# A change to a kernel

A Trainium2 kernel in raw Bass. Each change is traced through the code before it is run; then its result is given, and at the end why.

## The inputs

From the reference program:

~~~python
kernel_name = 'mk_rec_standalone_d1_rec_r8_160dc5'
~~~

The reference program's inputs, by name, type and shape:

~~~text
r_items: int32 [512, 50]
r_inputs: int32 [512, 50]
r_alias_inputs: int32 [512, 50]
L0_rec_item_features: float32 [12501, 128]
L0_rec_adj_row: int32 [150000]
L0_rec_adj_col: int32 [150000]
L0_rec_adj_val: float32 [150000]
L0_rec_emb: float32 [12501, 128]
L0_rec_w_1: float32 [256, 128]
L0_rec_w_2: float32 [128, 1]
L0_rec_glu1_w: float32 [128, 128]
L0_rec_glu1_b: float32 [128]
L0_rec_glu2_w: float32 [128, 128]
~~~

## The kernel

This version passes the check below. Parts that the changes do not touch are left out, as marked.

~~~python
from contextlib import ExitStack
import concourse.bass as bass
from concourse import mybir
ALU = mybir.AluOpType
ACT = mybir.ActivationFunctionType
AX_X = mybir.AxisListType.X
F32 = mybir.dt.float32
BF16 = mybir.dt.bfloat16
I32 = mybir.dt.int32
P = 128
W_K = 12.0
EPS = 1e-12
LAYERS = 2
def ge(eng, sem, value):
    if isinstance(value, int) and value <= 0:
        return
    eng.wait_ge(sem, value)
def recommender_program(nc, items, inputs, alias, features, adj_row, adj_col, adj_val, emb,
                        w_1, w_2, glu1_w, glu1_b, glu2_w, out):
    B, L = items.shape
    N, D = emb.shape
    E = adj_row.shape[0]
    BT = B // P
    BUCKET = 256
    NB = -(-N // BUCKET)
    ROWS = NB * BUCKET
# ... lines 27 to 40 stand in the diff
    REM = N - (NS - 1) * 512
    TW = -(-NT // 3)
    with ExitStack() as ctx:
        def sb(name, shape, dt=F32):
# ... lines 45 to 51 stand in the diff
        big = sb("big", [P, ROWS])
        ring = sb("ring", [P, 2 * L * D])
        at = [0]
        def carve(base, words, dt=F32):
            v = base[:, at[0]:at[0] + words]
            at[0] += words
            return v if dt == F32 else v.bitcast(dt)
        e_row = carve(big, ECOLS, I32)
# ... lines 60 to 80 stand in the diff
        xT = carve(big, 2 * LG * P).rearrange("p (s n) -> p s n", s=2)
        ysum = carve(big, 2 * LG * P).rearrange("p (s n) -> p s n", s=2)
        nh2 = carve(big, 2 * LG * P).rearrange("p (s n) -> p s n", s=2)
        dmask = carve(big, 2 * LG * P).rearrange("p (s l n) -> p s l n", s=2, l=LG)
        hsT = carve(big, P)
        bias2 = carve(big, P)
        beta = carve(big, L)
        sess = carve(big, 4 * D).rearrange("p (s d) -> p s d", s=4)
        selT = carve(big, P)
        junk = carve(big, D)
# ... lines 91 to 129 stand in the diff
        it_f = sb("it_f", [P, BT, L])
        it_n = sb("it_n", [P, BT, L])
        al_f = sb("al_f", [P, BT, L])
        mask = sb("mask", [P, BT, L])
# ... lines 134 to 137 left out
        sidi = sb("sidi", [P, L, BT], I32)
# ... lines 139 to 152 left out
        bank = [ctx.enter_context(nc.psum_tensor(f"bank{i}", [P, 512], F32)) for i in range(8)]
        def octv(b):
            return bank[b][:, 0:NB * C].rearrange("p (b t) -> p b t", t=C)
        s_edge = sem("s_edge")
        s_sess = sem("s_sess")
        s_wts = sem("s_wts")
        s_cst = sem("s_cst")
        s_gate = sem("s_gate")
# ... lines 161 to 178 stand in the diff
        s_S = sem("s_S")
        s_mm = sem("s_mm")
        s_acc = sem("s_acc")
        s_t1 = sem("s_t1")
# ... lines 183 to 228 left out
        assert NB % GRP == 0
        emb_full = N // P
        emb_rest = N - emb_full * P
        tab = [t.rearrange("(g p) d -> p g d", p=P) for t in (table1, combined)]
# ... lines 233 to 239 stand in the diff
            for n, (dst, src) in enumerate(((e_row, adj_row), (e_col, adj_col), (e_val, adj_val))):
                sp.dma_start(dst[:, 0:COLS], src[0:COLS * P].rearrange("(p t) -> p t", t=COLS)).then_inc(s_edge, 16)
# ... lines 242 to 253 stand in the diff
                a, b = 2 * GRP * r, 2 * GRP * (r + 1)
                sp.dma_start(tab[0][:, a:b, :], big_rows[:, a:b, :]).then_inc(s_t1w, 16)
            sp.wait_ge(s_t1w, 16 * (NB // GRP))
            sp.dma_start(big_rows[:, 0:emb_full, :],
                         emb[0:emb_full * P, :].rearrange("(g p) d -> p g d", p=P)).then_inc(s_eld, 16)
            sp.wait_ge(s_fz, 1)
            sp.dma_start(big_rows[0:emb_rest, emb_full, :], emb[emb_full * P:N, :]).then_inc(s_eld, 16)
            sp.wait_ge(s_fz, 2)
            sp.dma_start(feat_rows[0:emb_rest, emb_full, :], features[emb_full * P:N, :]).then_inc(s_fld, 16)
            sp.dma_start(feat_rows[:, 0:emb_full, :],
                         features[0:emb_full * P, :].rearrange("(g p) d -> p g d", p=P)).then_inc(s_fld, 16)
            for r in range(NB // GRP):
                sp.wait_ge(s_cmb, GRP * (r + 1))
                a, b = 2 * GRP * r, 2 * GRP * (r + 1)
                sp.dma_start(tab[1][:, a:b, :], big_rows[:, a:b, :]).then_inc(s_cw, 16)
            for bt in range(BT):
                for q in range(-(-NS // 2)):
                    m = (-(-NS // 2)) * bt + q
                    sp.wait_ge(s_sca, m + 1)
                    if 2 * q + 1 < NS:
                        sp.wait_ge(s_scv, (NS // 2) * bt + q + 1)
                    a, b = 1024 * q, min(1024 * q + 1024, N)
                    sp.dma_start(out[bt * P:(bt + 1) * P, a:b], ostage[:, m % 4, 0:b - a]).then_inc(s_out[m % 4], 16)
            total = (-(-NS // 2)) * BT
            for i in range(4):
                sp.wait_ge(s_out[i], 16 * ((total - i + 3) // 4))
        @block.gpsimd
        def _(pool):
            pool.memset(acc[:, :], 0.0).then_inc(s_cst, 1)
            pool.memset(gate[:, :], 0.0).then_inc(s_gate, 1)
# ... lines 284 to 293 stand in the diff
            pool.iota(iota_l[:, :], [[1, L]], base=0, channel_multiplier=0,
# ... lines 295 to 301 stand in the diff
                               pattern=[[1, P]], channel_multiplier=-1).then_inc(s_cst, 1)
            def opened(n, waits):
                pool.wait_ge(s_gate, n + 1)
# ... lines 305 to 323 stand in the diff
                    pool.indirect_dma_start(msg[:, s, :], None, source,
                                            bass.IndirectOffsetOnAxis(cring[:, s:s + 1], 0)).then_inc(s_g[s], 16)
            for layer, source in enumerate((emb, table1)):
                if layer:
                    pool.wait_ge(s_t1w, 16 * (NB // GRP))
                for c in range(2):
                    gather_step(layer, source, c, c)
                with pool.Fori(1, NST // 2) as i:
                    for h in range(2):
                        gather_step(layer, source, 2 * i + h, h)
            pool.wait_ge(s_cw, 16 * (NB // GRP))
            pool.wait_ge(s_sid, 1)
            for bt in range(BT):
# ... lines 337 to 339 left out
                for l in range(L):
                    pool.indirect_dma_start(seq[:, half, l, :], None, combined,
                                            bass.IndirectOffsetOnAxis(sidi[:, l, bt:bt + 1], 0)
                                            ).then_inc(s_sq[half * NG + l // LG], 16)
        @block.scalar
        def _(act):
            for dst, src in ((it_i, items), (al_i, alias), (in_i, inputs)):
                act.dma_start(dst[:, :, :], src.rearrange("(b p) l -> p b l", p=P)).then_inc(s_sess, 16)
            act.dma_start(w1a[:, :], w_1[0:D, :]).then_inc(s_wts, 16)
            act.dma_start(w1b[:, :], w_1[D:2 * D, :]).then_inc(s_wts, 16)
            act.dma_start(w2c[:, :], w_2).then_inc(s_wts, 16)
            act.dma_start(g1[:, :], glu1_w).then_inc(s_wts, 16)
# ... lines 352 to 367 stand in the diff
            for g in range(NB):
                act.wait_ge(s_g2r, g + 1)
                for q in range(2):
                    ge(act, s_ssq, 2 * g + q - 1)
                    act.activation(sqj[:, q, :], acc[:, (2 * g + q) * D:(2 * g + q + 1) * D], ACT.Square,
                                   scale=1.0 / (LAYERS + 1), accum_out=ssq[:, 2 * g + q:2 * g + q + 1]).then_inc(s_ssq, 1)
# ... lines 374 to 376 left out
            for g in range(NB):
                ge(act, s_gnT, g - 1)
                for q in range(2):
                    last = act.activation(gnr[:, g % 2, q, :], acc[:, (2 * g + q) * D:(2 * g + q + 1) * D], ACT.Copy,
                                          scale=ginv2[:, 2 * g + q:2 * g + q + 1])
                last.then_inc(s_gn, 1)
            for bt in range(BT):
                for k in range(NG):
# ... lines 385 to 387 left out
                    act.copy(xT[:, m % 2, 0:w * P], bank[m % 2][:, 0:w * P]).then_inc(s_xc, 1)
# ... lines 389 to 391 left out
                    for j in range(w):
                        l = LG * k + j
                        last = act.activation(nh1[:, l * P:(l + 1) * P], bank[2 + m % 2][:, j * P:(j + 1) * P],
                                              ACT.Tanh, bias=posb[:, L - 1 - l:L - l])
                    last.then_inc(s_th, 1)
                act.wait_ge(s_x, NG * (bt + 1))
                act.copy(hsT[:, :], bank[4][:, 0:P]).then_inc(s_hsc, 1)
# ... lines 399 to 406 left out
                for n in range(0, NS, 2):
# ... lines 408 to 411 left out
                        act.wait_ge(s_out[m % 4], 16 * (m // 4))
                    act.copy(ostage[:, m % 4, 0:w], bank[5][:, 0:w]).then_inc(s_sca, 1)
        @block.vector
        def _(dve):
# ... lines 416 to 422 stand in the diff
                ins.then_inc(s_v, 1)
                dve.wait_ge(s_v, chain[0])
            dve.wait_ge(s_edge, 96)
# ... lines 426 to 459 stand in the diff
            link(dve.tensor_scalar(it_n[:, :, :], it_f[:, :, :], 0.0, float(N), ALU.is_lt, ALU.mult))
            link(dve.tensor_tensor(it_f[:, :, :], it_f[:, :, :], it_n[:, :, :], ALU.add))
            link(dve.tensor_scalar(it_n[:, :, :], it_f[:, :, :], 0.0, float(N - 1), ALU.max, ALU.min))
            link(dve.tensor_scalar(mask[:, :, :], in_i[:, :, :], 0.0, None, ALU.not_equal))
            link(dve.tensor_reduce(mcnt[:, :], mask[:, :, :], AX_X, ALU.add))
# ... lines 465 to 551 stand in the diff
                        dve.tensor_copy(big[:, 2 * D * g:2 * D * (g + 1)], bank[6][:, 0:2 * D]).then_inc(s_t1v, 1)
                    dve.wait_ge(s_t1w, 16 * (NB // GRP))
                    dve.memset(big_rows[:, emb_full, :], 0.0).then_inc(s_fz, 1)
            dve.memset(feat_rows[:, emb_full, :], 0.0).then_inc(s_fz, 1)
            dve.wait_ge(s_eld, 32)
            for g in range(NB):
                cols = slice(2 * D * g, 2 * D * (g + 1))
                dve.wait_ge(s_t2, g + 1)
                dve.tensor_tensor(acc[:, cols], bank[5 + g % 2][:, 0:2 * D], big[:, cols], ALU.add).then_inc(s_g2r, 1)
# ... lines 561 to 563 left out
                dve.scalar_tensor_tensor(big[:, cols], acc[:, cols], 1.0 / (LAYERS + 1), ring[:, cols],
                                         ALU.mult, ALU.add).then_inc(s_cmb, 1)
# ... lines 566 to 570 left out
            dve.tensor_scalar(ginv2[:, :], ginv[:, :], 1.0 / (LAYERS + 1), None, ALU.mult).then_inc(s_gi, 1)
            for g in range(NB):
                dve.wait_ge(s_gnT, g + 1)
                dve.tensor_copy(acc[:, 2 * D * g:2 * D * (g + 1)], bank[5 + g % 2][:, 0:2 * D]).then_inc(s_gnc, 1)
            dve.wait_ge(s_cw, 16 * (NB // GRP))
            for bt in range(BT):
                half = bt % 2
                for k in range(NG):
# ... lines 579 to 581 left out
                    for j in range(w):
                        last = dve.tensor_scalar(dmask[:, m % 2, j, :], ident[:, :],
                                                 maskn[:, bt, LG * k + j:LG * k + j + 1], None, ALU.mult)
                    last.then_inc(s_dm, 1)
                dve.wait_ge(s_p2, bt + 1)
                dve.tensor_scalar(bias2[:, :], bank[7][:, 0:P], b1c[:, 0:1], None, ALU.add).then_inc(s_b2, 1)
                dve.wait_ge(s_b2, bt + 1)
                for k in range(NG):
# ... lines 590 to 593 left out
                    dve.tensor_tensor(ysum[:, m % 2, 0:w * P].rearrange("p (l n) -> p l n", n=P),
                                      bank[5 + m % 2][:, 0:w * P].rearrange("p (l n) -> p l n", n=P),
                                      bias2[:, :].unsqueeze(1).broadcast_to([P, w, P]), ALU.add).then_inc(s_ya, 1)
                dve.wait_ge(s_bt, NG * (bt + 1))
                dve.tensor_tensor(beta[:, :], bank[7][:, 256:256 + L], mask[:, bt, :], ALU.mult).then_inc(s_bm, 1)
                dve.wait_ge(s_bm, bt + 1)
                for l in range(L):
                    if l >= 2:
                        dve.wait_ge(s_v, chain[0] + l - 1)
                        dve.scalar_tensor_tensor(sess[:, l % 4, :], seq[:, half, l, :], beta[:, l:l + 1],
                                                 sess[:, (l - 2) % 4, :], ALU.mult, ALU.add).then_inc(s_v, 1)
                    else:
                        dve.tensor_scalar(sess[:, l, :], seq[:, half, l, :], beta[:, l:l + 1], None,
                                          ALU.mult).then_inc(s_v, 1)
                chain[0] += L
                dve.wait_ge(s_v, chain[0])
                dve.tensor_tensor(junk[:, :], sess[:, (L - 1) % 4, :], sess[:, (L - 2) % 4, :], ALU.add).then_inc(s_ss, 1)
# ... lines 611 to 618 left out
                dve.tensor_scalar(sess[:, 1, :], junk[:, :], rown[:, 3:4], W_K, ALU.mult, ALU.mult).then_inc(s_sn, 1)
                dve.wait_ge(s_sT, bt + 1)
                dve.tensor_copy(selT[:, :], bank[7][:, 384:384 + P]).then_inc(s_sTc, 1)
                for n in range(1, NS, 2):
                    m = (-(-NS // 2)) * bt + n // 2
                    dve.wait_ge(s_sc, NS * bt + n + 1)
                    if m >= 4:
                        dve.wait_ge(s_out[m % 4], 16 * (m // 4))
                    dve.tensor_copy(ostage[:, m % 4, 512:1024], bank[6][:, :]).then_inc(s_scv, 1)
# ... lines 628 to 664 stand in the diff
                    pe.wait_ge(s_g[h * T + u], 16 * ((NST // 2) * layer + it + 1))
                    pe.wait_ge(s_S, j + 1)
                    ge(pe, s_acc, j + 2 - PR)
                    pe.matmul(bank[u % PR][:, 0:BUCKET], msg[:, h * T + u, :], onehot[:, u % SR, :],
                              start=True, stop=True).then_inc(s_mm, 1)
            for layer in range(LAYERS):
                for c in range(2):
                    products(layer, c, 0, c)
                with pe.Fori(1, NST // 2) as i:
                    for h in range(2):
                        products(layer, 2 * i + h, i, h)
                pe.wait_ge(s_acc, NT * (layer + 1) + 1)
                for g in range(NB):
# ... lines 678 to 681 left out
                    for q in range(2):
                        last = pe.transpose(bank[5 + g % 2][:, q * D:(q + 1) * D],
                                            acc[:, (2 * g + q) * D:(2 * g + q + 1) * D], ident[:, :])
                    last.then_inc((s_t1, s_t2)[layer], 1)
            for g in range(NB):
# ... lines 687 to 690 left out
                for q in range(2):
                    last = pe.transpose(bank[5 + g % 2][:, q * D:(q + 1) * D], gnr[:, g % 2, q, :], ident[:, :])
                last.then_inc(s_gnT, 1)
            for bt in range(BT):
# ... lines 695 to 701 left out
                for k in range(NG):
# ... lines 703 to 712 left out
                    for j in range(w):
                        last = pe.transpose(bank[m % 2][:, j * P:(j + 1) * P], seq[:, half, LG * k + j, :], ident[:, :])
                    last.then_inc(s_x, 1)
# ... lines 716 to 722 left out
                def read_out(k):
# ... lines 724 to 729 left out
                    for j in range(w):
                        l = LG * k + j
                        last = pe.matmul(bank[7][:, 256 + l:257 + l], nh2[:, m % 2, j * P:(j + 1) * P], w2c[:, :],
                                         start=True, stop=True)
                    last.then_inc(s_bt, 1)
# ... lines 735 to 749 left out
                pe.transpose(bank[7][:, 384:384 + P], sess[:, 1, :], ident[:, :]).then_inc(s_sT, 1)
# ... lines 751 to 779 left out
~~~

## The check

Each version is built for the chip and then run in the instruction-level simulator with its race detector on. The run must end, and the outputs must be finite and agree with the reference within bounds. A version can fail by a data race, a semaphore race, a deadlock, NaN or inf, wrong values, a read of memory that it has not written, or a refusal by the build. The simulator fills memory that was never written with NaN and refuses most reads of bytes that still belong to an earlier tile. The race detector takes semaphore waits and drains, with what follows from them, as order. Queue order serves between TensorE's matmuls and transposes, except in the row-tile case below; on another engine it does not order a compute instruction's write after an earlier compute instruction's read, whatever the distance. It also counts as data races, when nothing orders them, two engines on one PSUM bank and 32-partition quadrant, reads included; two matmuls from different row tiles of one tiling mode into one bank and quadrant; and two Pool instructions in which different Q7 cores both read or both write the same 16 partitions, the cores being counted from each operand's start partition. A wait on an engine's compute instruction covers its earlier compute instructions. Most reads of SBUF or PSUM bytes last written under another tensor's name are refused, padding included.

## Change 1, to the kernel above

~~~diff
--- before.py
+++ after.py
@@ -27,14 +27,18 @@
     COLS = E // P
     TAIL = E - COLS * P
     C = 8
-    NCH = -(-(COLS + 1) // C)
-    LAST = COLS + 1 - (NCH - 1) * C
-    ECOLS = NCH * C
-    NT = (E + NB * (P - 1)) // P
-    T = 10
+    SG = 10
+    GR = -(-(COLS + 1) // (C * SG))
+    R = 4
+    NK = -(-(SG * C * P + NB * (R - 1)) // (R * P))
+    LC = NK * R
+    ECOLS = (GR * SG + 1) * C
+    T = 20
+    NT = -(-((E + GR * NB * (R - 1) + NB * (P - 1)) // P) // T) * T
     NST = NT // T
+    FAR = float(2 ** 20)
     SR, PR = 10, 5
-    assert NT % T == 0 and NST % 2 == 0 and NCH % 2 == 1 and D == P and 0 < TAIL < P
+    assert NST % 2 == 0 and SG % 2 == 0 and D == P and 0 < TAIL < P and T % SR == 0 and SR % PR == 0
     LG = 4
     NG = -(-L // LG)
     NS = -(-N // 512)
@@ -45,7 +49,7 @@
             return ctx.enter_context(nc.sbuf_tensor(name, shape, dt))
         def sem(name):
             return ctx.enter_context(nc.semaphore(name))
-        slots = nc.dram_tensor("sorted_edges", [P * NT, 4], F32).ap()
+        slots = nc.dram_tensor("sorted_edges", [NT * P // R, 2 * R], F32).ap()
         table1 = nc.dram_tensor("table1", [ROWS, D], F32).ap()
         combined = nc.dram_tensor("combined", [ROWS, D], F32).ap()
         acc = sb("acc", [P, ROWS])
@@ -60,21 +64,30 @@
         e_col = carve(big, ECOLS, I32)
         e_val = carve(big, ECOLS)
         bkt_i = carve(big, ECOLS, I32)
-        pay = carve(big, ECOLS * 4).rearrange("p (t w) -> p t w", w=4)
         bkt = carve(big, ECOLS // 2, BF16)
-        eqm = carve(big, ECOLS // 2, BF16)
-        eqj = carve(big, ECOLS // 2, BF16)
-        eqk = carve(big, ECOLS // 2, BF16)
+        col_f = carve(big, ECOLS)
+        code = carve(big, ECOLS)
+        block_at = carve(big, NK * P)
         assert at[0] <= ROWS
         at[0] = 0
         tile_iota = carve(ring, NT)
         tile_ge = carve(ring, NT // 2, BF16)
+        at_p = carve(ring, 2 * C * P).rearrange("p (h t n) -> p h t n", h=2, t=C)
+        at_c = carve(ring, 2 * C * 2 * LC).rearrange("p (h t w n) -> p h t w n", h=2, t=C, w=2)
+        begun = carve(ring, NK * P)
+        gofs = carve(ring, GR * NB).rearrange("p (g b) -> p g b", g=GR)
+        delta = carve(ring, GR * (NB + 1)).rearrange("p (g b) -> p g b", g=GR)
+        dstep = carve(ring, GR * (NB + 1)).rearrange("p (g b) -> p g b", g=GR)
+        rank = carve(ring, NB * C).rearrange("p (b t) -> p b t", t=C)
+        assert at[0] <= 2 * L * D
+        sorted_rows = big[:, 0:-(-NT // P) * 2 * P].rearrange("p (m s w) -> p m s w", w=2, s=P)
         at[0] = 0
-        meta = carve(ring, NT * 4, F32)
+        m_code = carve(ring, NT, I32)
+        m_lo = carve(ring, NT)
+        m_val = carve(ring, NT)
+        m_col = carve(ring, NT, I32)
         msg = carve(ring, 2 * T * D).rearrange("p (s d) -> p s d", d=D)
         onehot = carve(ring, SR * BUCKET).rearrange("p (s r) -> p s r", r=BUCKET)
-        mring = carve(ring, 2 * T * 4)
-        cring = carve(ring, 2 * T, I32)
         assert at[0] <= 2 * L * D
         at[0] = 0
         nh1 = carve(big, L * P)
@@ -91,39 +104,51 @@
         rown = carve(big, 8)
         assert at[0] <= ROWS
         seq = ring[:, :].rearrange("p (h l d) -> p h l d", h=2, l=L)
-        ostage = sb("ostage", [P, 4, 512 * 2])
+        stage = sb("stage", [P, 4 * 512 * 2])
+        ostage = stage[:, :].rearrange("p (s n) -> p s n", s=4)
         gnr = sb("gnr", [P, 2, 2, D])
         ident = sb("ident", [P, P])
         ones = sb("ones", [P, P])
         onesb = sb("onesb", [P, P], BF16)
         lower = sb("lower", [P, P], BF16)
-        zerob = sb("zerob", [P, P], BF16)
         iota_r = sb("iota_r", [P, BUCKET])
-        iota_b = sb("iota_b", [P, NB])
         iota_bc = sb("iota_bc", [P, NB, C], BF16)
         iota_l = sb("iota_l", [P, L])
-        gate = sb("gate", [P, 2])
-        counts = sb("counts", [P, NB])
+        gate = sb("gate", [P, 3])
         toti = sb("toti", [P, NB], I32)
         toti2 = sb("toti2", [P, NB], I32)
         sqj = sb("sqj", [P, 2, D])
-        rown0 = sb("rown0", [P, 1])
+        prime = sb("prime", [P, 1])
+        tot = sb("tot", [P, NB])
+        gcnt_now = sb("gcnt_now", [P, NB])
         ginv2 = sb("ginv2", [P, 2 * NB])
         ntile = sb("ntile", [P, NB])
         cum = sb("cum", [P, NB])
         start = sb("start", [P, NB])
         junkb = sb("junkb", [P, NB])
+        at[0] = 0
+        counts = [carve(stage, GR * NB, dt).rearrange("p (g b) -> p g b", b=NB) for dt in (F32, I32, I32, F32, F32)]
+        gcnt, gpad_i, gpad_j, gpad, gcum = counts
+        lstart = sb("lstart", [P, GR + 1, NB + 1])
+        lscol = sb("lscol", [NB + 1, GR])
+        dscol = sb("dscol", [NB + 1, GR])
+        dsnow = sb("dsnow", [NB + 1, 1])
+        block_id = sb("block_id", [P, NK])
+        block_to = sb("block_to", [P, NK], I32)
+        iota_p4 = sb("iota_p4", [P, P])
+        iota_c4 = sb("iota_c4", [P, NK, R])
+        moved = sb("moved", [P, LC, 2])
+        mlo = sb("mlo", [P, 2 * T])
+        mval = sb("mval", [P, 2 * T])
+        cring = sb("cring", [P, 2 * T], I32)
         startc = sb("startc", [P, 1])
         tile_off = sb("tile_off", [1, NT], I32)
         base = sb("base", [P, 2, NB])
         oh = sb("oh", [P, 2, NB, C], BF16)
-        rank = sb("rank", [P, NB, C])
         posf = sb("posf", [P, C])
         posi = sb("posi", [P, C], I32)
-        pos_p = sb("pos_p", [P, C], I32)
-        pos_j = sb("pos_j", [P, C], I32)
-        slot_i = sb("slot_i", [P, 2, C], I32)
-        pring = sb("pring", [P, 2, C * 4])
+        place_i = sb("place_i", [P, 2, C], I32)
+        place_f = sb("place_f", [P, 2, 2, C])
         it_i = sb("it_i", [P, BT, L], I32)
         al_i = sb("al_i", [P, BT, L], I32)
         in_i = sb("in_i", [P, BT, L], I32)
@@ -161,18 +186,30 @@
         s_init = sem("s_init")
         s_zero = sem("s_zero")
         s_v = sem("s_v")
-        s_bkt = sem("s_bkt")
-        s_eqm = sem("s_eqm")
-        s_eqs = sem("s_eqs")
-        s_cntv = sem("s_cntv")
-        s_tot = sem("s_tot")
+        s_oh1 = sem("s_oh1")
+        s_h = sem("s_h")
+        s_red = sem("s_red")
+        s_ls = sem("s_ls")
+        s_lc = sem("s_lc")
+        s_lcc = sem("s_lcc")
         s_tge = sem("s_tge")
         s_toff = sem("s_toff")
         s_oh = sem("s_oh")
+        s_base = sem("s_base")
         s_rank = sem("s_rank")
         s_rel = sem("s_rel")
-        s_slot = sem("s_slot")
-        s_sct = [sem(f"s_sct{h}") for h in range(2)]
+        s_tot = sem("s_tot")
+        s_place = sem("s_place")
+        s_pm = sem("s_pm")
+        s_bg = sem("s_bg")
+        s_dst = sem("s_dst")
+        s_to = sem("s_to")
+        s_gev = sem("s_gev")
+        s_sct = sem("s_sct")
+        s_free = sem("s_free")
+        s_mtr = sem("s_mtr")
+        s_mtc = sem("s_mtc")
+        s_mta = sem("s_mta")
         s_meta = sem("s_meta")
         s_mr = sem("s_mr")
         s_g = [sem(f"s_g{u}") for u in range(2 * T)]
@@ -233,7 +270,6 @@
         big_rows = big[:, :].rearrange("p (g d) -> p g d", d=D)
         acc_rows = acc[:, :].rearrange("p (g d) -> p g d", d=D)
         feat_rows = ring[:, 0:ROWS].rearrange("p (g d) -> p g d", d=D)
-        HALVES = (NCH + 1) // 2, NCH // 2
         @block.sync
         def _(sp):
             sp.wait_ge(s_init, 3)
@@ -242,12 +278,14 @@
                 sp.dma_start(dst[0:TAIL, COLS:COLS + 1],
                              src[COLS * P:E].rearrange("(p t) -> p t", t=1)).then_inc(s_edge, 16)
             sp.wait_ge(s_cst, 1)
-            sp.dma_start(slots.rearrange("(p j) w -> p (j w)", p=P), acc[:, 0:NT * 4]).then_inc(s_zero, 16)
-            for h in range(2):
-                full = HALVES[h] if h != (NCH - 1) % 2 else HALVES[h] - 1
-                sp.wait_ge(s_sct[h], 16 * (C * full + (LAST if h == (NCH - 1) % 2 else 0)))
-            sp.wait_ge(s_toff, 3)
-            sp.dma_start(meta, slots.rearrange("(p j) w -> p (j w)", p=P)).then_inc(s_meta, 16)
+            sp.dma_start(slots.rearrange("(p x) w -> p (x w)", p=P), acc[:, 0:NT * 2]).then_inc(s_zero, 16)
+            sp.wait_ge(s_free, GR + 1)
+            lines = slots.rearrange("(j x) w -> j (x w)", x=P // R)
+            full = NT // P
+            sp.dma_start(big[:, 0:full * 2 * P].rearrange("p (m w) -> p m w", m=full),
+                         lines[0:full * P, :].rearrange("(m p) w -> p m w", p=P)).then_inc(s_meta, 16)
+            sp.dma_start(big[0:NT - full * P, full * 2 * P:(full + 1) * 2 * P], lines[full * P:NT, :]
+                         ).then_inc(s_meta, 16)
             for r in range(NB // GRP):
                 sp.wait_ge(s_t1a, (GRP * (r + 1) + 1) // 2)
                 sp.wait_ge(s_t1v, (GRP * (r + 1)) // 2)
@@ -284,10 +322,7 @@
             pool.memset(ones[:, :], 1.0).then_inc(s_cst, 1)
             pool.memset(ident[:, :], 0.0).then_inc(s_cst, 1)
             pool.memset(onesb[:, :], 1.0).then_inc(s_cst, 1)
-            pool.memset(zerob[:, :], 0.0).then_inc(s_cst, 1)
             pool.iota(iota_r[:, :], [[1, BUCKET]], base=0, channel_multiplier=0,
-                      allow_small_or_imprecise_dtypes=True).then_inc(s_cst, 1)
-            pool.iota(iota_b[:, :], [[1, NB]], base=0, channel_multiplier=0,
                       allow_small_or_imprecise_dtypes=True).then_inc(s_cst, 1)
             pool.iota(iota_bc[:, :, :], [[1, NB], [0, C]], base=0, channel_multiplier=0,
                       allow_small_or_imprecise_dtypes=True).then_inc(s_cst, 1)
@@ -295,7 +330,15 @@
                       allow_small_or_imprecise_dtypes=True).then_inc(s_cst, 1)
             pool.iota(tile_iota[:, :], [[1, NT]], base=0, channel_multiplier=0,
                       allow_small_or_imprecise_dtypes=True).then_inc(s_cst, 1)
-            pool.wait_ge(s_cst, 10)
+            pool.iota(iota_p4[:, :], [[R, P]], base=0, channel_multiplier=0,
+                      allow_small_or_imprecise_dtypes=True).then_inc(s_cst, 1)
+            pool.iota(iota_c4[:, :, :], [[R * P, NK], [1, R]], base=0, channel_multiplier=0,
+                      allow_small_or_imprecise_dtypes=True).then_inc(s_cst, 1)
+            pool.iota(block_at[:, :], [[R, NK * P]], base=0, channel_multiplier=0,
+                      allow_small_or_imprecise_dtypes=True).then_inc(s_cst, 1)
+            pool.iota(block_id[:, :], [[P, NK]], base=0, channel_multiplier=1,
+                      allow_small_or_imprecise_dtypes=True).then_inc(s_cst, 1)
+            pool.wait_ge(s_cst, 12)
             pool.affine_select(out=ident[:, :], in_=ident[:, :], compare_op=ALU.not_equal, fill=1.0, base=0,
                                pattern=[[-1, P]], channel_multiplier=1).then_inc(s_cst, 1)
             pool.affine_select(out=lower[:, :], in_=onesb[:, :], compare_op=ALU.is_gt, fill=0.0, base=0,
@@ -305,19 +348,19 @@
                 for s, v in waits:
                     ge(pool, s, v)
                 pool.tensor_tensor(gate[:, 0:1], gate[:, 1:2], gate[:, 1:2], ALU.add).then_inc(s_gate, 1)
-            def scatter_step(c, h, n):
-                opened(c, [(s_slot, c + 1)])
-                for t in range(n):
-                    k = TAIL if n == LAST and t == LAST - 1 else P
-                    pool.indirect_dma_start(slots, bass.IndirectOffsetOnAxis(slot_i[0:k, h, t:t + 1], 0),
-                                            pring[0:k, h, 4 * t:4 * t + 4], None).then_inc(s_sct[h], 16)
+            pool.sem_inc(s_free, 1)
             pool.wait_ge(s_zero, 16)
-            with pool.Fori(0, NCH // 2) as i:
-                for h in range(2):
-                    scatter_step(2 * i + h, h, C)
-            scatter_step(NCH - 1, (NCH - 1) % 2, LAST)
+            with pool.Fori(0, GR) as g:
+                opened(g, [(s_gev, g + 2), (s_to, g + 1)])
+                for k in range(NK):
+                    pool.indirect_dma_start(slots, bass.IndirectOffsetOnAxis(block_to[:, k:k + 1], 0),
+                                            moved[:, k * R:(k + 1) * R, :].rearrange("p r w -> p (r w)"), None,
+                                            bounds_check=NT * P // R - 1, oob_is_err=False).then_inc(s_sct, 16)
+                pool.wait_ge(s_free, g + 1)
+                pool.wait_ge(s_sct, 16 * NK * (g + 1))
+                pool.tensor_tensor(gate[:, 2:3], gate[:, 1:2], gate[:, 1:2], ALU.add).then_inc(s_free, 1)
             def gather_step(layer, source, c, h):
-                opened(NCH + NST * layer + c, [(s_mr, NST * layer + c + 1)] +
+                opened(GR + NST * layer + c, [(s_mr, NST * layer + c + 1)] +
                        ([(s_mm, NT * layer + T * (c - 1))] if not (isinstance(c, int) and c < 2) else []))
                 for u in range(T):
                     s = h * T + u
@@ -352,16 +395,22 @@
             act.dma_start(g2[:, :], glu2_w).then_inc(s_wts, 16)
             act.dma_start(b1c[:, :], glu1_b.rearrange("(p o) -> p o", o=1)).then_inc(s_wts, 16)
             act.dma_start(erow[:, :], emb[0:L, :]).then_inc(s_wts, 16)
-            for n in range(NB // 2):
-                act.wait_ge(s_eqm, n + 1)
-                ge(act, s_eqs, n)
-                act.activation(eqk, eqm, ACT.Copy, accum_out=counts[:, 2 * n + 1:2 * n + 2]).then_inc(s_eqs, 1)
             act.wait_ge(s_wT, 3)
             act.copy(g1T[:, :], bank[5][:, 0:D]).then_inc(s_wTc, 1)
             act.copy(g2T[:, :], bank[5][:, D:2 * D]).then_inc(s_wTc, 1)
             act.copy(eT[:, :], bank[5][:, 2 * D:2 * D + L]).then_inc(s_wTc, 1)
             act.wait_ge(s_pos, 1)
             act.copy(posb[:, :], bank[6][:, 0:L]).then_inc(s_posc, 1)
+            act.sem_inc(s_gev, 1)
+            with act.Fori(0, GR) as g:
+                act.wait_ge(s_pm, 2 + SG * (g + 1))
+                act.wait_ge(s_free, g + 1)
+                act.copy(moved[:, :, :].rearrange("p c w -> p w c"),
+                         bank[4][:, 0:2 * LC].rearrange("p (w c) -> p w c", w=2)).then_inc(s_gev, 1)
+            for m in range(-(-NT // P)):
+                w = min(P, NT - P * m)
+                act.wait_ge(s_mtr, m + 1)
+                act.copy(m_val[:, m * P:m * P + w], bank[m % 2][:, P:P + w]).then_inc(s_mta, 1)
             for g in range(0, NB, 2):
                 act.wait_ge(s_t1, g + 1)
                 act.copy(big[:, 2 * D * g:2 * D * (g + 1)], bank[5][:, 0:2 * D]).then_inc(s_t1a, 1)
@@ -416,7 +465,7 @@
             dve.memset(e_row[:, COLS:ECOLS], -1).then_inc(s_init, 1)
             dve.memset(e_col[:, COLS:ECOLS], 0).then_inc(s_init, 1)
             dve.memset(e_val[:, COLS:ECOLS], 0.0).then_inc(s_init, 1)
-            dve.memset(pay[:, :, 3:4], 0.0).then_inc(s_init, 1)
+            dve.memset(lstart[:, GR, :], 0.0).then_inc(s_init, 1)
             chain = [0]
             def link(ins):
                 chain[0] += 1
@@ -426,34 +475,58 @@
             dve.wait_ge(s_init, 4)
             link(dve.tensor_single_scalar(bkt_i, e_row, BUCKET.bit_length() - 1, ALU.arith_shift_right))
             link(dve.tensor_copy(bkt, bkt_i))
-            for b in range(NB):
-                if b % 2:
-                    ge(dve, s_eqs, b // 2)
-                    dve.tensor_scalar(eqm, bkt, float(b), None, ALU.is_equal).then_inc(s_eqm, 1)
-                else:
-                    ge(dve, s_cntv, b // 2)
-                    dve.tensor_scalar(eqj, bkt, float(b), 0.0, ALU.is_equal, ALU.add,
-                                      accum_out=counts[:, b:b + 1]).then_inc(s_cntv, 1)
-            link(dve.tensor_single_scalar(bkt_i, e_row, BUCKET - 1, ALU.bitwise_and))
-            dve.tensor_copy(pay[:, :, 0:1], bkt_i.unsqueeze(2)).then_inc(s_bkt, 1)
-            dve.tensor_scalar(pay[:, :, 1:2], e_col.unsqueeze(2), 0.0, float(N - 1), ALU.max, ALU.min).then_inc(s_bkt, 1)
-            dve.tensor_copy(pay[:, :, 2:3], e_val.unsqueeze(2)).then_inc(s_bkt, 1)
-            dve.wait_ge(s_tot, 1)
-            link(dve.tensor_scalar(toti[:, :], bank[4][:, 0:NB], float(P - 1), None, ALU.add))
+            dve.sem_inc(s_red, 1)
+            dve.wait_ge(s_cst, 14)
+            with dve.Fori(0, GR) as g:
+                for s in range(SG):
+                    dve.wait_ge(s_h, SG * g + s + 1)
+                    dve.tensor_tensor(oh[:, s % 2, :, :], iota_bc[:, :, :],
+                                      bkt[:, bass.ds((SG * g + s) * C, C)].unsqueeze(1).broadcast_to([P, NB, C]),
+                                      ALU.is_equal).then_inc(s_oh1, 1)
+                dve.wait_ge(s_h, SG * (g + 1) + 2)
+                dve.wait_ge(s_red, g + 1)
+                dve.tensor_reduce(gcnt_now[:, :], octv(4), AX_X, ALU.add).then_inc(s_red, 1)
+                dve.wait_ge(s_red, g + 2)
+                dve.tensor_copy(gcnt[:, bass.ds(g, 1), :], gcnt_now[:, :].unsqueeze(1)).then_inc(s_v, 1)
+            chain[0] += GR
+            dve.wait_ge(s_v, chain[0])
+            link(dve.tensor_scalar(gpad_i[:, :, :], gcnt[:, :, :], float(R - 1), None, ALU.add))
+            link(dve.tensor_single_scalar(gpad_j[:, :, :], gpad_i[:, :, :], -R, ALU.bitwise_and))
+            link(dve.tensor_copy(gpad[:, :, :], gpad_j[:, :, :]))
+            for g in range(GR):
+                last = dve.tensor_tensor_scan(gcum[:, g, :], ones[:, 0:NB], gpad[:, g, :], 0.0, ALU.mult, ALU.add)
+            link(last)
+            dve.tensor_copy(lstart[:, 0:GR, NB:NB + 1], gcum[:, :, NB - 1:NB])
+            link(dve.tensor_tensor(lstart[:, 0:GR, 0:NB], gcum[:, :, :], gpad[:, :, :], ALU.subtract))
+            link(dve.tensor_reduce(tot[:, :], gpad[:, :, :].rearrange("p g b -> p b g"), AX_X, ALU.add))
+            link(dve.tensor_scalar(toti[:, :], tot[:, :], float(P - 1), None, ALU.add))
             link(dve.tensor_single_scalar(toti2[:, :], toti[:, :], P.bit_length() - 1, ALU.arith_shift_right))
             link(dve.tensor_copy(ntile[:, :], toti2[:, :]))
-            dve.wait_ge(s_cst, 12)
             link(dve.tensor_tensor_scan(cum[:, :], ones[:, 0:NB], ntile[:, :], 0.0, ALU.mult, ALU.add))
             link(dve.tensor_tensor(start[:, :], cum[:, :], ntile[:, :], ALU.subtract))
-            link(dve.tensor_scalar(base[:, 0, :], start[:, :], float(P), None, ALU.mult))
+            link(dve.tensor_scalar(gofs[:, 0, :], start[:, :], float(P), None, ALU.mult))
+            for g in range(1, GR):
+                link(dve.tensor_tensor(gofs[:, g, :], gofs[:, g - 1, :], gpad[:, g - 1, :], ALU.add))
+            dve.memset(delta[:, :, NB:NB + 1], FAR)
+            link(dve.tensor_tensor(delta[:, :, 0:NB], gofs[:, :, :], lstart[:, 0:GR, 0:NB], ALU.subtract))
+            link(dve.tensor_scalar(delta[:, :, :], delta[:, :, :], 1.0 / R, None, ALU.mult))
+            dve.tensor_copy(dstep[:, :, 0:1], delta[:, :, 0:1])
+            dve.tensor_tensor(dstep[:, :, 1:NB + 1], delta[:, :, 1:NB + 1], delta[:, :, 0:NB], ALU.subtract).then_inc(s_ls, 1)
             link(dve.tensor_tensor_reduce(junkb[0:NB, :], start[0:NB, :], ident[0:NB, 0:NB], 1.0, 0.0,
                                           ALU.mult, ALU.add, startc[0:NB, :]))
             dve.tensor_scalar(tile_ge[0:NB, :], tile_iota[0:NB, :], startc[0:NB, 0:1], None, ALU.is_ge).then_inc(s_tge, 1)
+            dve.wait_ge(s_lc, 1)
+            dve.tensor_copy(lscol[:, :], bank[5][0:NB + 1, 0:GR])
+            dve.tensor_copy(dscol[:, :], bank[5][0:NB + 1, GR:2 * GR]).then_inc(s_lcc, 1)
             dve.wait_ge(s_tge, 2)
             for n in range(3):
                 a, b = n * TW, min(NT, (n + 1) * TW)
                 dve.tensor_scalar(tile_off[0:1, a:b], bank[5 + n][0:1, 0:b - a], -1.0, float(BUCKET),
                                   ALU.add, ALU.mult).then_inc(s_toff, 1)
+            link(dve.tensor_single_scalar(bkt_i, e_row, BUCKET - 1, ALU.bitwise_and))
+            link(dve.tensor_scalar(col_f, e_col, 0.0, float(N - 1), ALU.max, ALU.min))
+            link(dve.scalar_tensor_tensor(code, col_f, float(BUCKET), bkt_i, ALU.mult, ALU.add))
+            link(dve.scalar_tensor_tensor(code, bkt, 0.0, code, ALU.is_ge, ALU.mult))
             dve.wait_ge(s_sess, 48)
             dve.tensor_copy(al_f[:, :, :], al_i[:, :, :])
             link(dve.tensor_copy(it_f[:, :, :], it_i[:, :, :]))
@@ -465,87 +538,116 @@
             link(dve.reciprocal(mrec[:, :], mcnt[:, :]))
             for bt in range(BT):
                 link(dve.tensor_scalar(maskn[:, bt, :], mask[:, bt, :], mrec[:, bt:bt + 1], None, ALU.mult))
-            def build(c, h):
+            def build(n, h):
                 dve.tensor_tensor(oh[:, h, :, :], iota_bc[:, :, :],
-                                  bkt[:, bass.ds(c * C, C)].unsqueeze(1).broadcast_to([P, NB, C]),
+                                  bkt[:, bass.ds(n * C, C)].unsqueeze(1).broadcast_to([P, NB, C]),
                                   ALU.is_equal).then_inc(s_oh, 1)
-            def place(c, it, h, v0):
-                dve.wait_ge(s_rank, c + 1)
-                dve.tensor_tensor(rank[:, :, :], octv(h), base[:, h, :].unsqueeze(2).broadcast_to([P, NB, C]),
-                                  ALU.add).then_inc(s_rel, 1)
-                dve.tensor_tensor(base[:, 1 - h, :], base[:, h, :], bank[2 + h][:, 0:NB], ALU.add).then_inc(s_rel, 1)
-                dve.wait_ge(s_rel, 2 * c + 2)
-                dve.tensor_tensor(rank[:, :, :], rank[:, :, :], oh[:, h, :, :], ALU.mult).then_inc(s_v, 1)
-                dve.wait_ge(s_v, v0 + 1)
+            def sort_step(g, s, v):
+                n, h = SG * g + s, s % 2
+                build(n + 1, 1 - h)
+                dve.wait_ge(s_rank, n + 1)
+                if s < SG - 1:
+                    dve.tensor_tensor(base[:, 1 - h, :], base[:, h, :], bank[2 + h][:, 0:NB], ALU.add).then_inc(s_base, 1)
+                else:
+                    dve.tensor_copy(base[:, 1 - h, :], lstart[:, bass.ds(g + 1, 1), 0:NB].rearrange("p o b -> p (o b)")
+                                    ).then_inc(s_base, 1)
+                dve.tensor_tensor(rank[:, :, :], octv(h), oh[:, h, :, :], ALU.mult).then_inc(s_rel, 1)
+                dve.wait_ge(s_rel, n + 3)
                 dve.tensor_reduce(posf[:, :], rank[:, :, :].rearrange("p b t -> p t b"), AX_X, ALU.add).then_inc(s_v, 1)
-                dve.wait_ge(s_v, v0 + 2)
+                dve.wait_ge(s_v, v + 1)
                 dve.tensor_copy(posi[:, :], posf[:, :]).then_inc(s_v, 1)
-                dve.wait_ge(s_v, v0 + 3)
-                dve.tensor_single_scalar(pos_p[:, :], posi[:, :], P - 1, ALU.bitwise_and)
-                dve.tensor_single_scalar(pos_j[:, :], posi[:, :], P.bit_length() - 1,
-                                         ALU.arith_shift_right).then_inc(s_v, 1)
-                dve.wait_ge(s_v, v0 + 4)
-                ge(dve, s_sct[h], 16 * C * it)
-                dve.scalar_tensor_tensor(slot_i[:, h, :], pos_p[:, :], float(NT), pos_j[:, :], ALU.mult, ALU.add)
-                dve.tensor_copy(pring[:, h, :].rearrange("p (t w) -> p t w", w=4),
-                                pay[:, bass.ds(c * C, C), :]).then_inc(s_slot, 1)
+                dve.wait_ge(s_v, v + 2)
+                dve.tensor_single_scalar(place_i[:, 0, :], posi[:, :], (P - 1) * R, ALU.bitwise_and)
+                dve.tensor_single_scalar(place_i[:, 1, :], posi[:, :], ~((P - 1) * R), ALU.bitwise_and).then_inc(s_v, 1)
+                dve.wait_ge(s_v, v + 3)
+                dve.tensor_copy(place_f[:, h, :, :], place_i[:, :, :]).then_inc(s_v, 1)
+                dve.wait_ge(s_v, v + 4)
+                dve.wait_ge(s_pm, n + 1)
+                for t in range(C):
+                    e = n * C + t
+                    dve.tensor_scalar(at_p[:, h, t, :], iota_p4[:, :], place_f[:, h, 0, t:t + 1], None, ALU.is_equal)
+                    dve.tensor_scalar(at_c[:, h, t, 0, :], iota_c4[:, :, :].rearrange("p k r -> p (k r)"),
+                                      place_f[:, h, 1, t:t + 1], code[:, bass.ds(e, 1)], ALU.is_equal, ALU.mult)
+                    dve.tensor_scalar(at_c[:, h, t, 1, :], iota_c4[:, :, :].rearrange("p k r -> p (k r)"),
+                                      place_f[:, h, 1, t:t + 1], e_val[:, bass.ds(e, 1)], ALU.is_equal, ALU.mult
+                                      ).then_inc(s_place, 1)
+            def targets(g, part):
+                if part == 0:
+                    dve.tensor_copy(dsnow[:, :], dscol[:, bass.ds(g, 1)])
+                    dve.tensor_scalar(begun[0:NB + 1, :], block_at[0:NB + 1, :], lscol[:, bass.ds(g, 1)], None,
+                                      ALU.is_ge).then_inc(s_bg, 1)
+                else:
+                    dve.wait_ge(s_dst, g + 1)
+                    dve.wait_ge(s_free, g + 1)
+                    dve.tensor_tensor(block_to[:, :], bank[7][:, 0:NK], block_id[:, :], ALU.add).then_inc(s_to, 1)
             def session_rows(l):
                 for bt in range(BT):
                     dve.scalar_tensor_tensor(junkl[:, bt, :], iota_l[:, :], al_f[:, bt, bass.ds(l, 1)], it_n[:, bt, :],
                                              ALU.is_equal, ALU.mult, accum_out=sidf[:, bass.ds(l, 1), bt])
-            def sort_pair(it, v):
-                for h in range(2):
-                    build(2 * it + h + 1, 1 - h)
-                    place(2 * it + h, it, h, v + 4 * h)
-            dve.wait_ge(s_bkt, 3)
+            v0 = chain[0]
+            dve.wait_ge(s_lcc, 1)
+            dve.sem_inc(s_rel, 2)
+            dve.tensor_copy(base[:, 0, :], lstart[:, 0, 0:NB]).then_inc(s_base, 1)
             build(0, 0)
-            v0 = chain[0]
-            sort_pair(0, v0)
-            with dve.Fori(1, L + 1) as i:
-                sort_pair(i, v0 + 8 * i)
-                session_rows(i - 1)
-            with dve.Fori(L + 1, NCH // 2) as i:
-                sort_pair(i, v0 + 8 * i)
-            place(NCH - 1, NCH // 2, 0, v0 + 4 * (NCH - 1))
-            chain[0] = v0 + 4 * NCH
+            with dve.Fori(0, GR) as g:
+                for s in range(SG):
+                    sort_step(g, s, v0 + 4 * (SG * g + s))
+                    if s == 1:
+                        targets(g, 0)
+                    if s == 5:
+                        targets(g, 1)
+            chain[0] = v0 + 4 * SG * GR
+            with dve.Fori(0, L) as i:
+                dve.wait_ge(s_v, v0 + 4 * SG * GR + i)
+                session_rows(i)
+                dve.tensor_copy(prime[:, :], iota_l[:, 0:1]).then_inc(s_v, 1)
+            chain[0] += L
+            dve.wait_ge(s_v, chain[0])
             dve.tensor_copy(sidi[:, :, :], sidf[:, :, :]).then_inc(s_sid, 1)
+            for m in range(-(-NT // P)):
+                w = min(P, NT - P * m)
+                dve.wait_ge(s_mtr, m + 1)
+                dve.tensor_copy(m_code[:, m * P:m * P + w], bank[m % 2][:, 0:w]).then_inc(s_mtc, 1)
+            dve.wait_ge(s_mtc, -(-NT // P))
+            dve.tensor_single_scalar(m_col, m_code, BUCKET.bit_length() - 1, ALU.arith_shift_right)
+            link(dve.tensor_single_scalar(m_code, m_code, BUCKET - 1, ALU.bitwise_and))
+            link(dve.tensor_copy(m_lo, m_code))
+            dve.wait_ge(s_mta, -(-NT // P))
             def fetch(c, h, layer):
-                dve.tensor_copy(mring[:, h * T * 4:(h + 1) * T * 4], meta[:, bass.ds(c * T * 4, T * 4)])
-                dve.tensor_copy(cring[:, h * T:(h + 1) * T].unsqueeze(2),
-                                meta[:, bass.ds(c * T * 4, T * 4)].rearrange("p (t w) -> p t w", w=4)[:, :, 1:2]
-                                ).then_inc(s_mr, 1)
-            def round_step(layer, c, h, first=False, last=False):
+                dve.tensor_copy(mlo[:, h * T:(h + 1) * T], m_lo[:, bass.ds(c * T, T)])
+                dve.tensor_copy(mval[:, h * T:(h + 1) * T], m_val[:, bass.ds(c * T, T)])
+                dve.tensor_copy(cring[:, h * T:(h + 1) * T], m_col[:, bass.ds(c * T, T)]).then_inc(s_mr, 1)
+            def one_hot(u):
+                dve.tensor_scalar(onehot[:, u % SR, :], iota_r[:, :], mlo[:, u:u + 1], mval[:, u:u + 1],
+                                  ALU.is_equal, ALU.mult).then_inc(s_S, 1)
+            def round_step(layer, c, h, last=False):
+                if not last:
+                    fetch(c + 1, 1 - h, layer)
                 for u in range(T):
-                    if not first:
-                        dve.wait_ge(s_mm, NT * layer + T * (c - 1) + u + 1)
-                    if not last:
-                        if u == 0:
-                            dve.wait_ge(s_mr, NST * layer + c + 1)
-                        o = (h * T + u) * 4
-                        dve.tensor_scalar(onehot[:, u % SR, :], iota_r[:, :], mring[:, o:o + 1], mring[:, o + 2:o + 3],
-                                          ALU.is_equal, ALU.mult).then_inc(s_S, 1)
-                    if not first:
-                        off = dve.value_load(tile_off[0:1, bass.ds(T * (c - 1) + u, 1)], min_val=0,
-                                             max_val=ROWS - BUCKET)
-                        ge(dve, s_acc, NT * layer + T * (c - 1) + u + 1)
-                        dve.tensor_tensor(acc[:, bass.ds(off, BUCKET)], acc[:, bass.ds(off, BUCKET)],
-                                          bank[u % PR][:, 0:BUCKET], ALU.add).then_inc(s_acc, 1)
-            dve.memset(rown0[:, :], 0.0).then_inc(s_acc, 1)
-            dve.wait_ge(s_meta, 16)
-            dve.wait_ge(s_toff, 3)
+                    j = NT * layer + T * c + u
+                    dve.wait_ge(s_mm, j + 1)
+                    if not last or u + SR < T:
+                        if u + SR == T:
+                            dve.wait_ge(s_mr, NST * layer + c + 2)
+                        one_hot((h * T + u + SR) % (2 * T))
+                    off = dve.value_load(tile_off[0:1, bass.ds(T * c + u, 1)], min_val=0, max_val=ROWS - BUCKET)
+                    dve.wait_ge(s_acc, j + 1)
+                    dve.tensor_tensor(acc[:, bass.ds(off, BUCKET)], acc[:, bass.ds(off, BUCKET)],
+                                      bank[u % PR][:, 0:BUCKET], ALU.add).then_inc(s_acc, 1)
+            dve.sem_inc(s_acc, 1)
             dve.wait_ge(s_zero, 16)
             for layer in range(LAYERS):
                 if layer:
                     dve.wait_ge(s_mm, NT)
                 fetch(0, 0, layer)
-                round_step(layer, 0, 0, first=True)
-                fetch(1, 1, layer)
+                dve.wait_ge(s_mr, NST * layer + 1)
+                for u in range(SR):
+                    one_hot(u)
                 with dve.Fori(0, NST // 2 - 1) as i:
                     for h in range(2):
-                        round_step(layer, 2 * i + h + 1, 1 - h)
-                        fetch(2 * i + h + 2, h, layer)
-                round_step(layer, NST - 1, 1)
-                round_step(layer, NST, 0, last=True)
+                        round_step(layer, 2 * i + h, h)
+                round_step(layer, NST - 2, 0)
+                round_step(layer, NST - 1, 1, last=True)
                 if layer == 0:
                     for g in range(1, NB, 2):
                         dve.wait_ge(s_t1, g + 1)
@@ -628,37 +730,78 @@
         @block.tensor
         def _(pe):
             pe.wait_ge(s_wts, 112)
-            pe.wait_ge(s_cst, 12)
+            pe.wait_ge(s_cst, 14)
             pe.transpose(bank[5][:, 0:D], g1[:, :], ident[:, :]).then_inc(s_wT, 1)
             pe.transpose(bank[5][:, D:2 * D], g2[:, :], ident[:, :]).then_inc(s_wT, 1)
             pe.transpose(bank[5][:, 2 * D:2 * D + L], erow[:, :], ident[0:L, 0:L]).then_inc(s_wT, 1)
-            pe.wait_ge(s_cntv, (NB + 1) // 2)
-            pe.wait_ge(s_eqs, NB // 2)
-            pe.matmul(bank[4][:, 0:NB], ones[:, :], counts[:, :], start=True, stop=True).then_inc(s_tot, 1)
             pe.wait_ge(s_wTc, 3)
             pe.matmul(bank[6][:, 0:L], w1a[:, :], eT[:, :], start=True, stop=True).then_inc(s_pos, 1)
             pe.wait_ge(s_posc, 1)
+            pe.sem_inc(s_h, 2)
+            with pe.Fori(0, GR) as g:
+                pe.wait_ge(s_red, g + 1)
+                for s in range(SG):
+                    pe.wait_ge(s_oh1, SG * g + s + 1)
+                    pe.matmul(octv(4), onesb[:, :], oh[:, s % 2, :, :], start=(s == 0), stop=(s == SG - 1)).then_inc(s_h, 1)
+            pe.wait_ge(s_ls, 1)
+            for g in range(GR):
+                pe.matmul(bank[5][0:NB + 1, g:g + 1], lstart[0:1, g, :], ones[0:1, 0:1], start=True, stop=True)
+                last = pe.matmul(bank[5][0:NB + 1, GR + g:GR + g + 1], dstep[0:1, g, :], ones[0:1, 0:1],
+                                 start=True, stop=True)
+            last.then_inc(s_lc, 1)
+            pe.wait_ge(s_lcc, 1)
             pe.wait_ge(s_tge, 1)
             for n in range(3):
                 a, b = n * TW, min(NT, (n + 1) * TW)
                 last = pe.matmul(bank[5 + n][0:1, 0:b - a], onesb[0:NB, 0:1], tile_ge[0:NB, a:b], start=True, stop=True)
             last.then_inc(s_tge, 1)
-            def rank_step(c, h):
-                pe.wait_ge(s_oh, c + 1)
-                ge(pe, s_rel, 2 * (c - 1))
-                pe.matmul(octv(h), lower[:, :], oh[:, h, :, :], start=True, stop=False, skip_group_check=True)
+            pe.wait_ge(s_toff, 3)
+            def rank_step(n, h):
+                pe.wait_ge(s_oh, n + 1)
+                pe.wait_ge(s_base, n + 1)
+                pe.wait_ge(s_rel, n + 1)
+                pe.matmul(octv(h), ones[0:1, 0:P], base[0:1, h, :].unsqueeze(2).broadcast_to([1, NB, C]),
+                          start=True, stop=False, skip_group_check=True)
+                pe.matmul(octv(h), lower[:, :], oh[:, h, :, :], start=False, stop=False, skip_group_check=True)
                 for k in range(1, C):
                     pe.matmul(octv(h)[:, :, k:C], onesb[:, :], oh[:, h, :, 0:C - k], start=False, stop=(k == C - 1),
                               skip_group_check=True)
                 for t in range(C):
                     last = pe.matmul(bank[2 + h][:, 0:NB], onesb[:, :], oh[:, h, :, t], start=(t == 0), stop=(t == C - 1))
                 last.then_inc(s_rank, 1)
-            for c in range(2):
-                rank_step(c, c)
-            with pe.Fori(1, NCH // 2) as i:
-                for h in range(2):
-                    rank_step(2 * i + h, h)
-            rank_step(NCH - 1, 0)
+            pe.sem_inc(s_pm, 2)
+            rank_step(0, 0)
+            with pe.Fori(0, GR) as g:
+                for s in range(SG):
+                    n, h = SG * g + s, s % 2
+                    if s < SG - 1:
+                        rank_step(n + 1, 1 - h)
+                    if s == 0:
+                        pe.wait_ge(s_gev, g + 1)
+                    for t in range(C):
+                        pe.wait_ge(s_place, n * C + t + 1)
+                        last = pe.matmul(bank[4][:, 0:2 * LC], at_p[:, h, t, :],
+                                         at_c[:, h, t, :, :].rearrange("p w c -> p (w c)"),
+                                         start=(s == 0 and t == 0), stop=(s == SG - 1 and t == C - 1),
+                                         skip_group_check=True)
+                    last.then_inc(s_pm, 1)
+                    if s == SG - 1:
+                        rank_step(n + 1, 1 - h)
+                    if s == 3:
+                        pe.wait_ge(s_bg, g + 1)
+                        for k in range(NK):
+                            last = pe.matmul(bank[7][:, k:k + 1], begun[0:NB + 1, k * P:(k + 1) * P], dsnow[:, :],
+                                             start=True, stop=True)
+                        last.then_inc(s_dst, 1)
+            pe.wait_ge(s_meta, 32)
+            pe.wait_ge(s_rel, 2 + SG * GR)
+            for m in range(-(-NT // P)):
+                w = min(P, NT - P * m)
+                ge(pe, s_mtc, m - 1)
+                ge(pe, s_mta, m - 1)
+                for q in range(2):
+                    last = pe.transpose(bank[m % 2][:, q * P:q * P + w], sorted_rows[0:w, m, :, q], ident[0:w, 0:w])
+                last.then_inc(s_mtr, 1)
             def products(layer, c, it, h):
                 for u in range(T):
                     j = NT * layer + T * c + u
~~~

### Trace

1. Hunks in order.
- Constants: groups of SG=10 steps, blocks of R=4, NK, LC, T 10→20.
- DRAM `slots` becomes [NT*P/R, 2R].
- `big` carve: `col_f`, `code`, `block_at`. `ring` carve: `at_p`, `at_c`, `begun`, `gofs`, `delta`, `dstep`, `rank`, then `m_code`, `m_lo`, `m_val`, `m_col`.
- `stage` aliases `ostage` and the count arrays; many new small tiles and semaphores.
- Sync: zero fill, then two `s_meta` loads into `big`.
- Pool: iotas, a group loop of NK scatters, `s_free`.
- ACT: counts removed; copies of bank 4 to `moved`; copies of banks 0/1 to `m_val`.
- DVE: histogram loop on bank 4, prefix sums, `sort_step`, `targets`, copies of banks 0/1 to `m_code`, new `round_step`.
- PE: histogram, rank, placement into bank 4, block targets into bank 7, transposes into banks 0/1.

2. `s_cst`. Pool now increments for acc, ones, ident, onesb, iota_r, iota_bc, iota_l, tile_iota (8), then iota_p4, iota_c4, block_at, block_id (12). `pool.wait_ge(s_cst, 12)` agrees, two selects make 14, and PE and DVE wait for 14. The counts agree.

3. Histogram loop: can `oh` be overwritten under a matmul? PE does `pe.sem_inc(s_h, 2)`. DVE step n waits n+1: n=0 and n=1 pass at once; n=2 needs 3, so matmul 0 is done; n=12 needs 13, so matmul 10 is done. The group end waits SG*(g+1)+2, so all of that group's matmuls are complete. DVE then reduces bank 4, and PE's next group waits `s_red` g+2. PE and DVE alternate on bank 4.

4. Placement arithmetic. `place_i[:,0]` is pos & 508, that is 4 times bits 2..8, compared with `iota_p4` = 4n. `place_i[:,1]` keeps bits 0..1 and multiples of 512, compared with `iota_c4` = 512k+r. With NB up to 64 (`octv` fits 512 words at C=8), NK = ceil((10240+3NB)/512) = 21, LC = 84 and 2*LC = 168 columns fit bank 4. Padding edges have bucket -1, hence position 0, but `code` is multiplied by `bkt >= 0` and `e_val` is 0, so they add zero.

5. Sort waits: is there a cycle? DVE step n builds `oh` n+1, waits `s_rank` n+1, then raises `s_base` to n+2 and `s_rel` to n+3. PE's `rank_step(n+1)` needs `s_oh` n+2, `s_base` n+2, `s_rel` n+2. At n=0, rank_step(0) needs 1, 1, 1, which the initial copy, `build(0, 0)` and `dve.sem_inc(s_rel, 2)` give. `dve.wait_ge(s_pm, n + 1)` is met by the initial 2 for n=0 and 1, then by placement n-2. At s=9 PE places first and ranks afterwards; DVE has all it needs for placement 9. The last rank, n=SG*GR, reads `bkt` columns that exist since ECOLS=(GR*SG+1)*C.

6. Block targets. DVE raises `s_bg` after s=1, PE waits for it at s=3, DVE waits `s_dst` at s=5. PE reaches s=3 with only DVE steps through 3 finished, so no cycle forms. Bank 7 is rewritten only after the next `s_bg`, which is behind DVE's read.

7. Group hand-off. ACT waits `s_pm` 2+10(g+1) and `s_free` g+1, copies bank 4, raises `s_gev` to g+2. Pool waits g+2 and `s_to` g+1, scatters NK times, waits 16*NK*(g+1), raises `s_free` to g+2. PE's next first placement waits `s_gev` g+2 in terms of its own group. `moved` and bank 4 are handed over in order, and `s_free` ends at GR+1, the value Sync awaits before the reload. Full counts only are waited for on `s_sct`, as the Trainium skill's DMA page asks.

8. Reload into `big`: do `code`, `e_val` or `block_at` still have readers? Their DVE reads precede `s_place` or `s_bg` increments, which reach Sync through PE, ACT or DVE, then Pool and `s_free`. Closed. Each row of `lines` holds 32 blocks of 8 words, 256 words, matching `sorted_rows`.

9. Transposes. PE writes both fields of chunk m into one bank:
`bank[m % 2][:, q*P:q*P + w]` for q=0, 1, then one `s_mtr` increment. The readers:
- DVE: `dve.wait_ge(s_mtr, m + 1)`, then `dve.tensor_copy(m_code[...], bank[m % 2][:, 0:w])`, raising `s_mtc`.
- ACT: `act.wait_ge(s_mtr, m + 1)`, then `act.copy(m_val[...], bank[m % 2][:, P:P + w])`, raising `s_mta`.

Is one reader held behind the other? At m=0 both are released by `s_mtr`=1 and both read bank 0, all 128 partitions, columns 0:128 and 128:256. ACT waits on nothing from DVE in this loop, and DVE does not wait on `s_mta` until after its whole loop. At m=1 the pair is on bank 1; at m=2 PE waits `s_mtc` 1 and `s_mta` 1, which orders PE behind both but not the two readers. The last chunk is the same. Disjoint columns do not help: the Trainium skill's PSUM page counts a ScalarE read with a VectorE read on one bank and quadrant as a collision. The check counts reads as well. So an unordered pair exists on every schedule, from m=0.

10. The split after it: `m_col` is computed from `m_code` with no increment, and the next instruction writes `m_code` in place (`bitwise_and`, inside `link`, whose wait follows the write). This is a write after an earlier read on DVE with only queue order between them, which the check does not accept as order. Possibly a second race of the same kind.

11. Remaining main loop. `one_hot` for slot u+SR follows `dve.wait_ge(s_mm, j + 1)`, the matmul that read that slot. `fetch(c + 1, 1 - h)` overwrites `mlo` whose readers lie behind `s_acc` waits of the previous round, and `cring` whose gathers lie behind `s_mm`. `s_mr` NST*layer+c+2 is raised by that fetch. Nothing new arises.

12. Weighing. No hang or illegal operand appears in the printed sort. The first fault met is the ACT and DVE pair on bank 0 at m=0, with no wait between them. Unprinted lines cannot order the two loops, which are printed whole. The forecast is a data race, a PSUM bank conflict between the `m_code` and `m_val` copies.

Verdict before the run: it fails with a data race (chance of passing: 4 in 100).

### Result

The version failed with a data race.

~~~text
PsumBankConflict: PSUM bank conflict (core 0): DVE READ(bank0) and the earlier Activation READ(bank0) both use PSUM bank 0, partitions 0-31, and nothing orders them: the earlier instruction is Activation instruction #30 and engine DVE is only synchronized with Activation instructions through #29.
Prior Instruction I-1566 : ACT TensorCopy wait:S[s_mtr]>=1 out=[dt.float32@ring_set+2480:[[12800, 128], [1, 128]]] in=[dt.float32@bank0_set+128:[[512, 128], [1, 128]]]  update:S[s_mta]++1
Current Instruction I-4686 : DVE TensorCopy wait:S[s_mtr]>=1 out=[dt.int32@ring_set:[[12800, 128], [1, 128]]] in=[dt.float32@bank0_set:[[512, 128], [1, 128]]]  update:S[s_mtc]++1
~~~

## Trying a fix

Steps 9 and 10 found both faults, step 10's only a likely one. The message's ACT copy to `m_val`, I-1566, and DVE copy to `m_code`, I-4686, both wait only for `s_mtr`>=1 on bank 0. DVE must also wait for `s_mta`; the unlinked `m_col` read needs the same care before `bitwise_and`.

~~~diff
--- before.py
+++ after.py
@@ -608,7 +608,8 @@
                 w = min(P, NT - P * m)
                 dve.wait_ge(s_mtr, m + 1)
+                dve.wait_ge(s_mta, m + 1)
                 dve.tensor_copy(m_code[:, m * P:m * P + w], bank[m % 2][:, 0:w]).then_inc(s_mtc, 1)
             dve.wait_ge(s_mtc, -(-NT // P))
-            dve.tensor_single_scalar(m_col, m_code, BUCKET.bit_length() - 1, ALU.arith_shift_right)
+            link(dve.tensor_single_scalar(m_col, m_code, BUCKET.bit_length() - 1, ALU.arith_shift_right))
             link(dve.tensor_single_scalar(m_code, m_code, BUCKET - 1, ALU.bitwise_and))
             link(dve.tensor_copy(m_lo, m_code))
~~~

ACT's copy of chunk m now precedes DVE's, and PE's `s_mtc` wait already keeps ACT's chunk m+2 behind DVE's chunk m. ACT's copy loop needs nothing from DVE's, so no cycle forms. The added `link` raises `chain[0]` and `s_v` together, and later waits use `chain[0]`, so the counts stay aligned. The main risk is a fault in the gather rounds or in left-out lines that the first message hid. Chance of passing: 83 in 100.

The patched version passed the check.

The pass confirms the wait on `s_mta`; the patched version was not run on a chip. It cures the fault, giving up the overlap of one chunk's two copies. "DVE must also wait" is too strong: ACT waiting for `s_mtc` would order them too. Of the two in "Steps 9 and 10 found both faults", the run reported step 9's pair only; step 10's is not shown to be a fault. "ACT's copy loop needs nothing from DVE's" is too broad: through PE, ACT's chunk m+2 needs DVE's chunk m. No cycle forms even so, since each of these waits is for the same chunk or an earlier one.

## Why change 1 failed

The deciding rule is the check's: two engines on one PSUM bank and quadrant, reads included, must be ordered. The Trainium skill's PSUM page says the same of the chip, and disjoint columns do not help. Before the change these lines had no such pair: the DMA loaded `meta` straight into SBUF.

A chip could return wrong data: that page measured ScalarE-read against VectorE-read raising `PSUM_COLLISION`, with wrong data, when the streams overlap. This kernel on a chip: not run.

The trace in hindsight. Step 9 decided it: right banks, columns, semaphore values and pair, as in the message.

Step 10 took its pair for a race by the check's rule on a write after an earlier read, but the one message printed does not report it. It is not "of the same kind" as step 9's: it is one engine in SBUF, not two engines on a PSUM bank. The patched version adds the `link` together with the bank's wait, so its pass does not show that the `link` was needed, and settles nothing about a chip.

Step 7's `s_gev` g+2 is in terms of the group just copied, not of the next group's "own": the code's `pe.wait_ge(s_gev, g + 1)` takes the next group's own g. The hand-off it describes is unaffected. Step 4's bound, NB up to 64, follows from the printed `octv` in a 512-word bank at C=8; the value of NB is not printed.

To carry over. When a change lets two engines read or write PSUM with no wait between them, as when one semaphore increment releases both, check that they use different banks or different 32-partition quadrants, or that waits put one after the other; disjoint columns of a bank are not enough.
